# Softmax-attention stage: re-staged software pipeline with paired layer-norm loads, a vector-summed softmax denominator, resized pools, and later binding setup

A Trainium2 kernel in Tile, reviewed for correctness before it was run.

## The reference

~~~python
import numpy as np
import jax
import jax.numpy as jnp
def _softmax(x, axis=-1):
    return jax.nn.softmax(x, axis=axis)
def _gelu(x):
    return jax.nn.gelu(x, approximate=True)
def _silu(x):
    return jax.nn.silu(x)
def _sigmoid(x):
    return jax.nn.sigmoid(x)
def _layernorm(x, axis=-1, eps=1e-05):
    m = jnp.mean(x, axis=axis, keepdims=True)
    v = jnp.var(x, axis=axis, keepdims=True)
    return (x - m) / jnp.sqrt(v + eps)
def _scatter_add(tgt, idx, src, axis=0):
    return tgt.at[idx].add(src)
def _segment_sum(src, seg, n):
    return jax.ops.segment_sum(src, seg, n)
kernel_name = 'mk_hybrid_d1_jaxref_r4_d09ad8'
def setup_inputs(seed: int=0):
    np.random.seed(seed)
    _w = jnp.asarray
    def _L0_attn_a_setup():
        import jax, jax.numpy as jnp
        import numpy as np
        HEADS = 32
        key = jax.random.key(seed)
        ks = jax.random.split(key, 5)
        H = 1024
        B, S = (2, 512)
        w_scale = 1.0 / np.sqrt(H)
        return {'x': jax.random.normal(ks[0], (B, S, H), dtype=jnp.float32), 'attn_qkvw': jax.random.normal(ks[1], (H, 3 * H), dtype=jnp.float32) * w_scale, 'attn_qkvb': jax.random.normal(ks[2], (3 * H,), dtype=jnp.float32) * 0.02, 'attn_ow': jax.random.normal(ks[3], (H, H), dtype=jnp.float32) * w_scale, 'attn_ob': jax.random.normal(ks[4], (H,), dtype=jnp.float32) * 0.02}
    _L0_attn_a_in = _L0_attn_a_setup()
    def _L0_attn_b_setup():
        import jax, jax.numpy as jnp
        import numpy as np
        HDC_DIM = 1024
        N_HEADS = 4
        HEAD_DIM = HDC_DIM // N_HEADS
        def _ste_sign(w):
            alpha = jnp.mean(jnp.abs(w), axis=-1, keepdims=True)
            hard = alpha * jnp.sign(w)
            hard = jnp.where(hard == 0, alpha, hard)
            return jax.lax.stop_gradient(hard - w) + w
        key = jax.random.key(seed)
        kx, kq, kk, kv = jax.random.split(key, 4)
        B, T = (4, 512)
        x = jax.random.normal(kx, (B, T, HDC_DIM), dtype=jnp.float32)
        bv_q = jax.random.normal(kq, (N_HEADS, HEAD_DIM), dtype=jnp.float32) * 0.02
        bv_k = jax.random.normal(kk, (N_HEADS, HEAD_DIM), dtype=jnp.float32) * 0.02
        bv_v = jax.random.normal(kv, (N_HEADS, HEAD_DIM), dtype=jnp.float32) * 0.02
        return {'x': x, 'bv_q': bv_q, 'bv_k': bv_k, 'bv_v': bv_v}
    _L0_attn_b_in = _L0_attn_b_setup()
    def _L0_ffn_setup():
        import jax, jax.numpy as jnp
        import numpy as np
        IN_F = 1024
        OUT_F = 1024
        N_CLUSTERS = 64
        THRESHOLD = 0.01
        TEMPERATURE = 0.1
        BATCH, SEQ = (4, 512)
        key = jax.random.key(seed)
        k1, k2, k3, k4, k5 = jax.random.split(key, 5)
        s = 1.0 / np.sqrt(IN_F)
        return {'input': jax.random.normal(k1, (BATCH, SEQ, IN_F), dtype=jnp.float32), 'weight': jax.random.normal(k2, (OUT_F, IN_F), dtype=jnp.float32) * s, 'bias': jax.random.uniform(k3, (OUT_F,), dtype=jnp.float32, minval=-s, maxval=s), 'centroids': jax.random.normal(k4, (N_CLUSTERS, IN_F), dtype=jnp.float32) * s, 'assignments': jax.random.randint(k5, (OUT_F,), 0, N_CLUSTERS, dtype=jnp.int32)}
    _L0_ffn_in = _L0_ffn_setup()
    _d = {'L0_attn_a_x': _L0_attn_a_in['x'], 'L0_attn_a_attn_qkvw': _L0_attn_a_in['attn_qkvw'], 'L0_attn_a_attn_qkvb': _L0_attn_a_in['attn_qkvb'], 'L0_attn_a_attn_ow': _L0_attn_a_in['attn_ow'], 'L0_attn_a_attn_ob': _L0_attn_a_in['attn_ob'], 'L0_attn_b_bv_q': _L0_attn_b_in['bv_q'], 'L0_attn_b_bv_k': _L0_attn_b_in['bv_k'], 'L0_attn_b_bv_v': _L0_attn_b_in['bv_v'], 'L0_ffn_weight': _L0_ffn_in['weight'], 'L0_ffn_bias': _L0_ffn_in['bias'], 'L0_ffn_centroids': _L0_ffn_in['centroids'], 'L0_ffn_assignments': _L0_ffn_in['assignments']}
    _x0 = _d['L0_attn_a_x']
    _d['L0_attn_a_x'] = jax.random.normal(jax.random.fold_in(jax.random.key(seed), 1), (8, 512, 1024), dtype=_x0.dtype)
    del _x0
    return _d
def reference(L0_attn_a_x, L0_attn_a_attn_qkvw, L0_attn_a_attn_qkvb, L0_attn_a_attn_ow, L0_attn_a_attn_ob, L0_attn_b_bv_q, L0_attn_b_bv_k, L0_attn_b_bv_v, L0_ffn_weight, L0_ffn_bias, L0_ffn_centroids, L0_ffn_assignments):
    def _L0_attn_a_ref(x, attn_qkvw, attn_qkvb, attn_ow, attn_ob):
        import jax, jax.numpy as jnp
        import numpy as np
        HEADS = 32
        B, S, H = x.shape
        hd = H // HEADS
        scale = 1.0 / np.sqrt(hd)
        qkv = x @ attn_qkvw + attn_qkvb
        qkv = qkv.reshape(B, S, 3, HEADS, hd)
        q = jnp.transpose(qkv[:, :, 0], (0, 2, 1, 3))
        k = jnp.transpose(qkv[:, :, 1], (0, 2, 1, 3))
        v = jnp.transpose(qkv[:, :, 2], (0, 2, 1, 3))
        scores = jnp.einsum('bhqd,bhkd->bhqk', q, k) * scale
        probs = jax.nn.softmax(scores, axis=-1)
        ctx = jnp.einsum('bhqk,bhkd->bhqd', probs, v)
        ctx = jnp.transpose(ctx, (0, 2, 1, 3)).reshape(B, S, H)
        return ctx @ attn_ow + attn_ob
    def _L0_attn_b_ref(x, bv_q, bv_k, bv_v):
        import jax, jax.numpy as jnp
        import numpy as np
        HDC_DIM = 1024
        N_HEADS = 4
        HEAD_DIM = HDC_DIM // N_HEADS
        def _ste_sign(w):
            alpha = jnp.mean(jnp.abs(w), axis=-1, keepdims=True)
            hard = alpha * jnp.sign(w)
            hard = jnp.where(hard == 0, alpha, hard)
            return jax.lax.stop_gradient(hard - w) + w
        B, T, D = x.shape
        H, HD = (N_HEADS, HEAD_DIM)
        scale = HD ** (-0.5)
        q_bind = _ste_sign(bv_q)
        k_bind = _ste_sign(bv_k)
        v_bind = _ste_sign(bv_v)
        xh = x.reshape(B, T, H, HD)
        Q = xh * q_bind
        K = xh * k_bind
        V = xh * v_bind
        scores = jnp.einsum('bthd,bshd->bhts', Q, K) * scale
        causal = jnp.tril(jnp.ones((T, T), dtype=bool))
        attn = jnp.where(causal, jax.nn.sigmoid(scores * 4.0), 0.0)
        out = jnp.einsum('bhts,bshd->bthd', attn, V)
        return out.reshape(B, T, D)
    def _L0_ffn_ref(input, weight, bias, centroids, assignments):
        import jax, jax.numpy as jnp
        import numpy as np
        IN_F = 1024
        OUT_F = 1024
        N_CLUSTERS = 64
        THRESHOLD = 0.01
        TEMPERATURE = 0.1
        BATCH, SEQ = (4, 512)
        shape = input.shape
        x = input.reshape(-1, shape[-1])
        dots = jax.nn.softmax(x @ centroids.T / TEMPERATURE, axis=-1)
        hits = dots > THRESHOLD
        query_sel = jnp.any(hits, axis=1)
        cluster_sel = jnp.any(hits, axis=0)
        row_sel = cluster_sel[assignments]
        dense = x @ weight.T + bias
        out = jnp.where(query_sel[:, None] & row_sel[None, :], dense, jnp.zeros((), dense.dtype))
        return out.reshape(*shape[:-1], -1)
    x = L0_attn_a_x
    x = x + _L0_attn_a_ref(_layernorm(x, axis=-1), L0_attn_a_attn_qkvw, L0_attn_a_attn_qkvb, L0_attn_a_attn_ow, L0_attn_a_attn_ob)
    x = x + _L0_ffn_ref(_layernorm(x, axis=-1), L0_ffn_weight, L0_ffn_bias, L0_ffn_centroids, L0_ffn_assignments)
    x = x + _L0_attn_b_ref(_layernorm(x, axis=-1), L0_attn_b_bv_q, L0_attn_b_bv_k, L0_attn_b_bv_v)
    x = x + _L0_ffn_ref(_layernorm(x, axis=-1), L0_ffn_weight, L0_ffn_bias, L0_ffn_centroids, L0_ffn_assignments)
    return x
_drawn_inputs = setup_inputs
def setup_inputs(seed=0):
    import zlib
    import numpy as np
    out = dict(_drawn_inputs(seed))
    spreads = {}
    factors = {'L0_attn_b_bv_q': 64.0, 'L0_attn_b_bv_k': 64.0}
    for name, (base, spread) in spreads.items():
        noise = np.random.default_rng([zlib.crc32(name.encode()), seed]).standard_normal(out[name].shape)
        drawn = base * np.exp(spread * noise) if base else spread * noise
        out[name] = jnp.asarray(drawn.astype(out[name].dtype))
    for name, factor in factors.items():
        out[name] = (out[name] * factor).astype(out[name].dtype)
    return out
~~~

## The kernel before

This version passed the check below.

~~~python
from collections import deque
from contextlib import ExitStack
from functools import partial
import numpy as np
import concourse.bass as bass
import concourse.tile as tile
from concourse import mybir
from concourse.bass import ts
from concourse.masks import make_identity
from concourse._compat import with_exitstack
F32 = mybir.dt.float32
BF16 = mybir.dt.bfloat16
I32 = mybir.dt.int32
AF = mybir.ActivationFunctionType
ALU = mybir.AluOpType
AX = mybir.AxisListType
PSUM = bass.MemoryType.PSUM
DRAM = bass.MemoryType.DRAM
P = 128
B, S, H = 8, 512, 1024
NT = B * S
NC = H // P
TPB = S // P
NTILE = NT // P
HEADS_A, HD_A = 32, 32
GH = P // HD_A
SCALE_A = 1.0 / float(np.sqrt(HD_A))
HEADS_B, HD_B = 4, 256
SIG_SCALE = 4.0 * HD_B ** -0.5
NCL = 64
THRESHOLD = 0.01
INV_TEMP = 1.0 / 0.1
EPS = 1e-5
class Consts:
    def __init__(self, nc, pool):
        self.ident = pool.tile([P, P], F32, name="ident")
        make_identity(nc, self.ident)
        self.eps = pool.tile([P, 1], F32, name="eps")
        nc.vector.memset(self.eps, EPS)
        self.ones = pool.tile([P, P], F32, name="ones")
        nc.vector.memset(self.ones, 1.0)
def layernorm(nc, pool, cst, tiles, outs):
    n = len(tiles)
    mv = pool.tile([P, n, 2], F32, tag="ln_mv", name="ln_mv")
    for i, x in enumerate(tiles):
        st = pool.tile([P, 2, 6], F32, tag="ln_st", name="ln_st")
        for j in range(2):
            nc.vector.bn_stats(st[:, j, :], x[:, ts(j, H // 2)])
        nc.vector.bn_aggr(mv[:, i, :], st)
    rstd = pool.tile([P, n], F32, tag="ln_rstd", name="ln_rstd")
    nc.scalar.activation(rstd, mv[:, :, 1], AF.Sqrt, bias=cst.eps)
    nc.vector.reciprocal(rstd, rstd)
    for i, (x, o) in enumerate(zip(tiles, outs)):
        nc.vector.tensor_scalar(o, x, mv[:, i, 0:1], rstd[:, i : i + 1], ALU.subtract, ALU.mult)
def transpose_rows(nc, psum, cst, src, dst):
    for half in range(2):
        tp = psum.tile([P, 4, P], F32, tag="tp", name="tp")
        for j in range(4):
            nc.tensor.transpose(tp[:, j, :], src[:, ts(half * 4 + j, P)], cst.ident)
        if half == 0:
            nc.vector.tensor_copy(dst[:, 0:4, :], tp)
        else:
            nc.scalar.copy(dst[:, 4:8, :], tp)
class Filler:
    def __init__(self):
        self.queue, self.done = deque(), set()
    def add(self, pieces, mark=None):
        self.queue.extend(pieces)
        if mark is not None:
            self.queue.append((0.0, mark))
    def _run_one(self):
        weight, what = self.queue.popleft()
        if callable(what):
            what()
        else:
            self.done.add(what)
        return weight
    def total(self):
        return sum(w for w, _ in self.queue)
    def take(self, budget):
        while self.queue and budget > 1e-6:
            budget -= self._run_one()
    def until(self, mark):
        while mark not in self.done:
            self._run_one()
def softmax_attention(ctx, tc, cst, x, qkvw, qkvb, vb, ow, ob, x1):
    nc = tc.nc
    ctx = ctx.enter_context(ExitStack())
    def sb(name, bufs):
        return ctx.enter_context(tc.tile_pool(name=name, bufs=bufs, reuse_waits="tile"))
    def ps(name, bufs):
        return ctx.enter_context(tc.tile_pool(name=name, bufs=bufs, space=PSUM, reuse_waits="tile"))
    fixed, big, wpool, xpool, rpool = sb("a_fixed", 1), sb("a_big", 2), sb("a_w", 2), sb("a_x", 4), sb("a_r", 2)
    small, qkpool, vpool, ptp, tmp = sb("a_small", 4), sb("a_qk", 3), sb("a_v", 3), sb("a_pt", 2), sb("a_tmp", 2)
    ps_s, ps_a, ps_m = ps("a_ps_s", 1), ps("a_ps_a", 1), ps("a_ps_m", 2)
    qkvb_s = fixed.tile([P, 3 * NC], F32, name="qkvb_s")
    nc.sync.dma_start(qkvb_s, qkvb)
    vb_s = fixed.tile([P, H], F32, name="vb_s")
    ow_s = fixed.tile([P, NC, H], F32, name="ow_s")
    ob_s = fixed.tile([P, H], F32, name="ob_s")
    ident_h = fixed.tile([P, P], BF16, name="ident_h")
    nc.vector.tensor_copy(ident_h, cst.ident)
    ones_h = fixed.tile([P, P], BF16, name="ones_h")
    nc.vector.memset(ones_h, 1.0)
    parts = [fixed.tile([P, TPB, GH, HD_A], BF16, name=f"parts_{i}") for i in range(2)]
    for t in parts:
        nc.vector.memset(t, 0.0)
    w_view = qkvw.rearrange("(c p) n -> p c n", p=P)
    xTs, ctxTs, state = {}, {}, {}
    filler = Filler()
    def norm_tasks(b):
        xTs[b] = big.tile([P, NC, S], F32, tag="xT", name=f"xT_{b}")
        tiles = [xpool.tile([P, H], F32, tag="x", name=f"x_{b}_{i}") for i in range(TPB)]
        st = {}
        def load():
            for i, t in enumerate(tiles):
                nc.sync.dma_start(t, x[ts(b * TPB + i, P), :])
        def stats(i):
            if i == 0:
                st["mv"] = small.tile([P, TPB, 2], F32, tag="ln_mv", name="ln_mv")
            part = small.tile([P, 2, 6], F32, tag="ln_st", name="ln_st")
            for j in range(2):
                nc.vector.bn_stats(part[:, j, :], tiles[i][:, ts(j, H // 2)])
            nc.vector.bn_aggr(st["mv"][:, i, :], part)
        def root():
            st["rstd"] = small.tile([P, TPB], F32, tag="ln_rstd", name="ln_rstd")
            nc.scalar.activation(st["rstd"], st["mv"][:, :, 1], AF.Sqrt, bias=cst.eps)
            nc.vector.reciprocal(st["rstd"], st["rstd"])
        def scale(i):
            nc.vector.tensor_scalar(
                tiles[i], tiles[i], st["mv"][:, i, 0:1], st["rstd"][:, i : i + 1], ALU.subtract, ALU.mult
            )
        def half(i, k):
            def go():
                tp = ps_m.tile([P, 4, P], F32, tag="mm", name="tp")
                for j in range(4):
                    nc.tensor.transpose(tp[:, j, :], tiles[i][:, ts(k * 4 + j, P)], cst.ident)
                dst = xTs[b][:, ts(k, 4), ts(i, P)]
                if k == 0:
                    nc.vector.tensor_copy(dst, tp)
                else:
                    nc.scalar.copy(dst, tp)
            return go
        side = [load] + [partial(stats, i) for i in range(TPB)] + [root] + [partial(scale, i) for i in range(TPB)]
        return side, [(0.45, half(i, k)) for i in range(TPB) for k in range(2)]
    def load_weights(n):
        g = n % NC
        ws = []
        for t in range(3):
            w = wpool.tile([P, NC, P], F32, tag=f"w{t}", name=f"w{t}_{n}")
            nc.sync.dma_start(w, w_view[:, :, ts(t * NC + g, P)])
            ws.append(w)
        state[n] = {"w": ws}
    def project_pieces(n):
        b, g = divmod(n, NC)
        st, pieces = state[n], []
        def qk(t, c):
            def go():
                if c == 0:
                    st["acc"] = ps_m.tile([P, S], F32, tag="mm", name="mm")
                nc.tensor.matmul(st["acc"], st["w"][t][:, c, :], xTs[b][:, c, :], start=(c == 0), stop=(c == NC - 1))
                if c == NC - 1:
                    bias = qkvb_s[:, t * NC + g : t * NC + g + 1]
                    o = qkpool.tile([P, S], F32, tag=f"qk{t}", name=f"qk{t}_{n}")
                    if t == 0:
                        nc.vector.tensor_scalar(o, st["acc"], bias, SCALE_A, ALU.add, ALU.mult)
                    else:
                        nc.scalar.activation(o, st["acc"], AF.Identity, bias=bias)
                    st["q" if t == 0 else "k"] = o
            return go
        def v(i, half):
            def go():
                if i == 0 and half == 0:
                    st["acc"] = ps_m.tile([P, TPB, P], F32, tag="mm", name="mm")
                for c in range(half * 4, half * 4 + 4):
                    nc.tensor.matmul(
                        st["acc"][:, i, :], xTs[b][:, c, ts(i, P)], st["w"][2][:, c, :],
                        start=(c == 0), stop=(c == NC - 1),
                    )
                if i == TPB - 1 and half == 1:
                    o = vpool.tile([P, TPB, P], F32, tag="v", name=f"v_{n}")
                    bias = vb_s[:, ts(g, P)].unsqueeze(1).to_broadcast([P, TPB, P])
                    nc.vector.tensor_tensor(o, st["acc"], bias, ALU.add)
                    st["v"] = o
            return go
        for t in range(2):
            pieces += [(0.86, qk(t, c)) for c in range(NC)]
        pieces += [(0.87, v(i, half)) for i in range(TPB) for half in range(2)]
        return pieces
    def out_pieces(b, k):
        i, half = divmod(k, 2)
        st = {}
        def mm(c):
            def go():
                if c == 0:
                    if half == 0:
                        st["r"] = rpool.tile([P, H], F32, tag="r", name=f"r_{b}_{i}")
                        nc.sync.dma_start(st["r"], x[ts(b * TPB + i, P), :])
                        nc.gpsimd.tensor_tensor(st["r"], st["r"], ob_s, ALU.add)
                        state[("r", b, i)] = st["r"]
                    st["acc"] = ps_m.tile([P, S], F32, tag="mm", name="mm")
                nc.tensor.matmul(
                    st["acc"], ctxTs[b][:, c, ts(i, P)], ow_s[:, c, ts(half, S)], start=(c == 0), stop=(c == NC - 1)
                )
                if c == NC - 1:
                    r = state[("r", b, i)]
                    nc.vector.tensor_tensor(r[:, ts(half, S)], st["acc"], r[:, ts(half, S)], ALU.add)
                    if half == 1:
                        nc.gpsimd.dma_start(x1[b][ts(i, P), :], state.pop(("r", b, i)))
            return go
        return [(0.86, mm(c)) for c in range(NC)]
    def rows_step(n, qt):
        st = state[n]
        if qt == 0:
            st["nmax"] = small.tile([P, TPB, GH], F32, tag="nmax", name=f"nmax_{n}")
        sc = ps_s.tile([P, GH, S], F32, tag="sc", name="sc")
        for h in range(GH):
            rows = ts(h, HD_A)
            nc.tensor.matmul(sc[:, h, :], st["q"][rows, ts(qt, P)], st["k"][rows, :], start=True, stop=True)
        nc.vector.tensor_reduce(st["nmax"][:, qt, :], sc, AX.X, ALU.max, negate=True)
    def split_max(n):
        st = state[n]
        part, rest = parts[n % 2], small.tile([P, TPB, GH], F32, tag="rest", name="rest")
        nc.vector.tensor_copy(part[:, :, :, 0], st["nmax"])
        nc.vector.tensor_tensor(rest, st["nmax"], part[:, :, :, 0], ALU.subtract)
        nc.vector.tensor_copy(part[:, :, :, 1], rest)
        nc.vector.tensor_tensor(rest, rest, part[:, :, :, 1], ALU.subtract)
        nc.vector.tensor_copy(part[:, :, :, 2], rest)
    def turn_max(n):
        st = state[n]
        tp = ps_m.tile([P, TPB, P], BF16, tag="mm", name="tpm")
        for qt in range(TPB):
            nc.tensor.transpose(tp[:, qt, :], parts[n % 2][:, qt, :, :].rearrange("p h c -> p (h c)"), ident_h)
        st["shift"] = small.tile([P, S], BF16, tag="shift", name=f"shift_{n}")
        nc.scalar.copy(st["shift"], tp.rearrange("p t q -> p (t q)"))
    def keys_step(n, kt):
        st = state[n]
        sc = ps_s.tile([P, GH, S], F32, tag="sc", name="sc")
        for h in range(GH):
            rows = ts(h, HD_A)
            nc.tensor.matmul(sc[:, h, :], st["k"][rows, ts(kt, P)], st["q"][rows, :], start=True, stop=False)
        for h in range(GH):
            rows = ts(h, HD_A)
            nc.tensor.matmul(sc[:, h, :], ones_h[rows, :], st["shift"][rows, :], start=False, stop=True)
        pT = ptp.tile([P, GH, S], F32, tag="pT", name=f"pT_{n}_{kt}")
        nc.scalar.activation(pT, sc, AF.Exp)
        st["pT", kt] = pT
    def values_step(n, kt):
        st = state[n]
        if kt == 0:
            st["av"] = ps_a.tile([P, S], F32, tag="av", name="av")
            st["den"] = ps_a.tile([P, S], F32, tag="den", name="den")
        pT, ends = st.pop(("pT", kt)), dict(start=(kt == 0), stop=(kt == TPB - 1))
        for h in range(GH):
            rows = ts(h, HD_A)
            nc.tensor.matmul(st["av"][rows, :], st["v"][:, kt, rows], pT[:, h, :], **ends)
        for h in range(GH):
            nc.tensor.matmul(st["den"][ts(h, HD_A), :], cst.ones[:, :HD_A], pT[:, h, :], **ends)
    def normalize(n):
        b, g = divmod(n, NC)
        if g == 0:
            ctxTs[b] = big.tile([P, NC, S], F32, tag="ctxT", name=f"ctxT_{b}")
        st = state.pop(n)
        rden = tmp.tile([P, S], F32, tag="rden", name="rden")
        nc.vector.reciprocal(rden, st["den"])
        nc.vector.tensor_tensor(ctxTs[b][:, g, :], st["av"], rden, ALU.mult)
    units = B * NC
    side = deque()
    def between(share):
        if side:
            side.popleft()()
        filler.take(share)
    with tc.manual_schedule():
        load_weights(0)
        tasks, pieces = norm_tasks(0)
        for task in tasks + [piece for _, piece in pieces]:
            task()
        nc.sync.dma_start(vb_s, vb.partition_broadcast(P))
        load_weights(1)
        for n in range(2):
            for _, piece in project_pieces(n):
                piece()
            if n == 0:
                nc.sync.dma_start(ow_s, ow.rearrange("(c p) n -> p c n", p=P))
                nc.sync.dma_start(ob_s, ob.partition_broadcast(P))
            if n == 0:
                load_weights(2)
        for n in range(-1, units):
            b, g = divmod(n, NC)
            ahead = n + 2
            if n >= 0 and ahead + 1 < units:
                load_weights(ahead + 1)
            if n >= 0 and b + 1 < B:
                if g == 1:
                    tasks, turns = norm_tasks(b + 1)
                    side.extend(tasks)
                if g == 4:
                    filler.add(turns)
            if n >= 0 and ahead < units:
                filler.add(project_pieces(ahead), mark=ahead)
            m = n - 1
            if m >= NC:
                filler.add(out_pieces(m // NC - 1, m % NC))
            share = filler.total() / 8
            for i in range(TPB):
                if n + 1 < units:
                    rows_step(n + 1, i)
                if i == 0 and n >= 1:
                    values_step(n - 1, TPB - 1)
                    normalize(n - 1)
                between(share)
                if n >= 0:
                    keys_step(n, i)
                    if i > 0:
                        values_step(n, i - 1)
                if i == TPB - 1 and n + 1 < units:
                    split_max(n + 1)
                between(share)
            if ahead < units and n >= 0:
                filler.until(ahead)
            if n + 1 < units:
                turn_max(n + 1)
        values_step(units - 1, TPB - 1)
        normalize(units - 1)
        filler.add(out_pieces(B - 2, NC - 1))
        for k in range(NC):
            filler.add(out_pieces(B - 1, k))
        filler.take(1e9)
class Ffn:
    def __init__(self, ctx, tc, cst, wT, bias, cT, assign):
        self.tc, self.cst, self.assign = tc, cst, assign
        nc = tc.nc
        pool = ctx.enter_context(tc.tile_pool(name="f_fixed", bufs=1, reuse_waits="tile"))
        self.cT = pool.tile([P, NC, NCL], F32, name="cT_s")
        nc.sync.dma_start(self.cT, cT.rearrange("(c p) n -> p c n", p=P))
        self.wT = pool.tile([P, NC, H], F32, name="wT_s")
        for c in range(NC):
            nc.sync.dma_start(self.wT[:, c, :], wT[ts(c, P), :])
        self.bias = pool.tile([P, H], F32, name="fb_s")
        nc.sync.dma_start(self.bias, bias.partition_broadcast(P))
        self.row_sel = pool.tile([P, H], F32, name="row_sel")
        self.query_sel = pool.tile([P, NTILE], F32, name="query_sel")
        self.hits = pool.tile([P, NCL], F32, name="hits")
    def run(self, x, dense_tile, dense_done):
        nc, cst = self.tc.nc, self.cst
        with ExitStack() as ctx:
            def sb(name, bufs):
                return ctx.enter_context(self.tc.tile_pool(name=name, bufs=bufs, reuse_waits="tile"))
            def ps(name, bufs):
                return ctx.enter_context(self.tc.tile_pool(name=name, bufs=bufs, space=PSUM, reuse_waits="tile"))
            xpool, tpool, small = sb("f_x", 3), sb("f_xT", 2), sb("f_small", 4)
            ps_t, ps_g, ps_d = ps("f_ps_t", 2), ps("f_ps_g", 2), ps("f_ps_d", 4)
            for t in range(NTILE):
                xt = xpool.tile([P, H], F32, tag="x", name=f"fx_{t}")
                nc.sync.dma_start(xt, x[t // TPB][ts(t % TPB, P), :])
                layernorm(nc, small, cst, [xt], [xt])
                xT = tpool.tile([P, NC, P], F32, tag="xT", name=f"fxT_{t}")
                transpose_rows(nc, ps_t, cst, xt, xT)
                logits = ps_g.tile([P, NCL], F32, tag="g", name="logits")
                for c in range(NC):
                    nc.tensor.matmul(logits, xT[:, c, :], self.cT[:, c, :], start=(c == 0), stop=(c == NC - 1))
                nmax = small.tile([P, 1], F32, tag="nmax", name="nmax")
                nc.vector.tensor_reduce(nmax, logits, AX.X, ALU.max)
                nc.vector.tensor_scalar_mul(nmax, nmax, -INV_TEMP)
                e = small.tile([P, NCL], F32, tag="e", name="e")
                den = small.tile([P, 1], F32, tag="den", name="den")
                nc.scalar.activation(e, logits, AF.Exp, bias=nmax, scale=INV_TEMP, accum_out=den)
                nc.vector.reciprocal(den, den)
                nc.vector.tensor_scalar(e, e, den, THRESHOLD, ALU.mult, ALU.is_gt)
                nc.vector.tensor_reduce(self.query_sel[:, t : t + 1], e, AX.X, ALU.max)
                if t == 0:
                    nc.vector.tensor_copy(self.hits, e)
                else:
                    nc.vector.tensor_max(self.hits, self.hits, e)
                d = dense_tile(t)
                for half in range(2):
                    cols = ts(half, S)
                    acc = ps_d.tile([P, S], F32, tag="d", name="acc")
                    for c in range(NC):
                        nc.tensor.matmul(acc, xT[:, c, :], self.wT[:, c, cols], start=(c == 0), stop=(c == NC - 1))
                    nc.vector.tensor_tensor(d[:, cols], acc, self.bias[:, cols], ALU.add)
                dense_done(t, d)
            self._rows(xpool, small, ps_g, ps_d)
    def _rows(self, pool, small, ps_g, ps_d):
        nc = self.tc.nc
        cluster = small.tile([NCL, 1], I32, tag="iota", name="cluster")
        nc.gpsimd.iota(cluster, pattern=[[0, 1]], base=0, channel_multiplier=1)
        cluster_f = small.tile([NCL, 1], F32, tag="iota_f", name="cluster_f")
        nc.vector.tensor_copy(cluster_f, cluster)
        assign = pool.tile([NCL, H], I32, tag="x", name="assign")
        nc.sync.dma_start(assign, self.assign.partition_broadcast(NCL))
        one_hot = pool.tile([NCL, H], F32, tag="x", name="one_hot")
        nc.vector.tensor_copy(one_hot, assign)
        nc.vector.tensor_scalar(one_hot, one_hot, cluster_f, None, ALU.is_equal)
        count = ps_g.tile([NCL, P], F32, tag="g", name="count")
        nc.tensor.matmul(count, self.hits, self.cst.ones, start=True, stop=True)
        cluster_sel = small.tile([NCL, P], F32, tag="e", name="cluster_sel")
        nc.vector.tensor_scalar(cluster_sel, count, 0.0, None, ALU.is_gt)
        for half in range(2):
            acc = ps_d.tile([P, S], F32, tag="d", name="acc")
            nc.tensor.matmul(acc, cluster_sel, one_hot[:, ts(half, S)], start=True, stop=True)
            nc.vector.tensor_copy(self.row_sel[:, ts(half, S)], acc)
    def gate(self, t, d, x):
        nc = self.tc.nc
        nc.vector.scalar_tensor_tensor(d, d, self.query_sel[:, t : t + 1], self.row_sel, ALU.mult, ALU.mult)
        nc.gpsimd.tensor_tensor(x, x, d, ALU.add)
def ste_sign(nc, pool, w, n, name):
    parts = w.shape[0]
    alpha = pool.tile([parts, n], F32, name=f"alpha_{name}")
    nc.vector.tensor_reduce(alpha, w, AX.X, ALU.add, apply_absolute_value=True)
    nc.vector.tensor_scalar_mul(alpha, alpha, 1.0 / HD_B)
    hard = pool.tile([parts, n, HD_B], F32, name=f"hard_{name}")
    nc.vector.tensor_scalar(hard, w, 0.0, 2.0, ALU.is_ge, ALU.mult)
    for h in range(n):
        nc.vector.tensor_scalar(hard[:, h, :], hard[:, h, :], -1.0, alpha[:, h : h + 1], ALU.add, ALU.mult)
    nc.vector.tensor_tensor(hard, hard, w, ALU.subtract)
    nc.vector.tensor_tensor(hard, hard, w, ALU.add)
    return hard
def bindings(tc, cst, pool, bv_q, bv_k, bv_v):
    nc = tc.nc
    qk_bind = pool.tile([P, NC], F32, name="qk_bind")
    v_bind = pool.tile([P, HEADS_B, HD_B], F32, name="v_bind")
    with ExitStack() as ctx:
        prep = ctx.enter_context(tc.tile_pool(name="prep", bufs=1, reuse_waits="tile"))
        psum = ctx.enter_context(tc.tile_pool(name="prep_ps", bufs=2, space=PSUM, reuse_waits="tile"))
        binds = []
        for name, src in (("q", bv_q), ("k", bv_k)):
            w = prep.tile([HEADS_B, 1, HD_B], F32, name=f"w_{name}")
            nc.sync.dma_start(w[:, 0, :], src)
            binds.append(ste_sign(nc, prep, w, 1, name))
        qkb = prep.tile([HEADS_B, HD_B], F32, name="qkb")
        nc.vector.tensor_tensor(qkb, binds[0][:, 0, :], binds[1][:, 0, :], ALU.mult)
        for j in range(2):
            tp = psum.tile([P, HEADS_B], F32, tag="tp", name="tp")
            nc.tensor.transpose(tp, qkb[:, ts(j, P)], cst.ident[:HEADS_B, :HEADS_B])
            nc.vector.tensor_copy(qk_bind.rearrange("p (h j) -> p h j", j=2)[:, :, j], tp)
        w = prep.tile([P, HEADS_B, HD_B], F32, name="w_v")
        nc.sync.dma_start(w.rearrange("p h d -> p (h d)"), bv_v.rearrange("h d -> (h d)").partition_broadcast(P))
        nc.vector.tensor_copy(v_bind, ste_sign(nc, prep, w, HEADS_B, "v"))
    return qk_bind, v_bind.rearrange("p h d -> p (h d)")
def sigmoid_attention(ctx, tc, cst, ffn, x1, dense, qk_bind, v_bind, x3):
    nc = tc.nc
    ctx = ctx.enter_context(ExitStack())
    def sb(name, bufs):
        return ctx.enter_context(tc.tile_pool(name=name, bufs=bufs, reuse_waits="tile"))
    def ps(name, bufs):
        return ctx.enter_context(tc.tile_pool(name=name, bufs=bufs, space=PSUM, reuse_waits="tile"))
    big, kpool, apool, dpool, lpool, small = (
        sb("c_big", 2), sb("c_k", 1), sb("c_a", 3), sb("c_d", 2), sb("c_l", 2), sb("c_small", 4)
    )
    ps_t, ps_s, ps_o = ps("c_ps_t", 2), ps("c_ps_s", 3), ps("c_ps_o", 2)
    for b in range(B):
        x2 = big.tile([P, TPB, H], F32, tag="x2", name=f"x2_{b}")
        xT = big.tile([P, NC, S], F32, tag="xT", name=f"cxT_{b}")
        v = big.tile([P, TPB, H], F32, tag="v", name=f"cv_{b}")
        for i in range(TPB):
            t = b * TPB + i
            nc.sync.dma_start(x2[:, i, :], x1[b][ts(i, P), :])
            d = dpool.tile([P, H], F32, tag="d", name=f"d_{t}")
            nc.sync.dma_start(d, dense[b][ts(i, P), :])
            ffn.gate(t, d, x2[:, i, :])
            xn = lpool.tile([P, H], F32, tag="xn", name=f"xn_{t}")
            layernorm(nc, small, cst, [x2[:, i, :]], [xn])
            transpose_rows(nc, ps_t, cst, xn, xT[:, :, ts(i, P)])
            nc.gpsimd.tensor_tensor(v[:, i, :], xn, v_bind, ALU.mult)
        kT = kpool.tile([P, NC, S], F32, tag="kT", name=f"kT_{b}")
        for c in range(NC):
            nc.scalar.activation(kT[:, c, :], xT[:, c, :], AF.Copy, scale=qk_bind[:, c : c + 1])
        for hp in range(HEADS_B // 2):
            ats = []
            for h in (2 * hp, 2 * hp + 1):
                at = apool.tile([P, TPB, S], F32, tag="at", name=f"at_{b}_{h}")
                for i in range(TPB):
                    n = S - i * P
                    sc = ps_s.tile([P, S], F32, tag="sc", name="sc")
                    for c in range(2):
                        nc.tensor.matmul(
                            sc[:, :n], kT[:, 2 * h + c, ts(i, P)], xT[:, 2 * h + c, i * P :],
                            start=(c == 0), stop=(c == 1),
                        )
                    nc.scalar.activation(at[:, i, i * P :], sc[:, :n], AF.Sigmoid, scale=SIG_SCALE)
                    nc.gpsimd.affine_select(
                        out=at[:, i, ts(i, P)], in_=at[:, i, ts(i, P)], pattern=[[1, P]],
                        compare_op=ALU.is_ge, fill=0.0, base=0, channel_multiplier=-1,
                    )
                ats.append(at)
            cols = ts(hp, 2 * HD_B)
            for j in range(TPB):
                acc = ps_o.tile([P, 2, HD_B], F32, tag="o", name="acc")
                for k, at in enumerate(ats):
                    for i in range(j + 1):
                        nc.tensor.matmul(
                            acc[:, k, :], at[:, i, ts(j, P)], v[:, i, ts(2 * hp + k, HD_B)],
                            start=(i == 0), stop=(i == j),
                        )
                nc.vector.tensor_tensor(
                    x2[:, j, cols], acc.rearrange("p k d -> p (k d)"), x2[:, j, cols], ALU.add
                )
        for i in range(TPB):
            nc.gpsimd.dma_start(x3[b][ts(i, P), :], x2[:, i, :])
@with_exitstack
def block_kernel(ctx, tc, x, qkvw, qkvb, vb, ow, ob, bv_q, bv_k, bv_v, wT, fbias, cT, assign, out):
    nc = tc.nc
    const = ctx.enter_context(tc.tile_pool(name="const", bufs=1))
    dram = ctx.enter_context(tc.tile_pool(name="dram", bufs=1, space=DRAM))
    cst = Consts(nc, const)
    qk_bind, v_bind = bindings(tc, cst, const, bv_q, bv_k, bv_v)
    x1 = [dram.tile([S, H], F32, name=f"x1_{b}") for b in range(B)]
    dense = [dram.tile([S, H], F32, name=f"dense_{b}") for b in range(B)]
    x3 = [dram.tile([S, H], F32, name=f"x3_{b}") for b in range(B)]
    with ExitStack() as stage:
        softmax_attention(stage, tc, cst, x, qkvw, qkvb, vb, ow, ob, x1)
    ffn = Ffn(ctx, tc, cst, wT, fbias, cT, assign)
    with tc.tile_pool(name="b_dense", bufs=3, reuse_waits="tile") as dpool:
        ffn.run(
            x1,
            lambda t: dpool.tile([P, H], F32, tag="d", name=f"bd_{t}"),
            lambda t, d: nc.gpsimd.dma_start(dense[t // TPB][ts(t % TPB, P), :], d),
        )
    with ExitStack() as stage:
        sigmoid_attention(stage, tc, cst, ffn, x1, dense, qk_bind, v_bind, x3)
    with tc.tile_pool(name="d_dense", bufs=1, reuse_waits="tile") as dpool:
        kept = [dpool.tile([P, H], F32, tag=f"d{t}", name=f"dd_{t}") for t in range(NTILE)]
        ffn.run(x3, lambda t: kept[t], lambda t, d: None)
        with tc.tile_pool(name="d_x", bufs=4, reuse_waits="tile") as xpool:
            for t in range(NTILE):
                xt = xpool.tile([P, H], F32, tag="x", name=f"dx_{t}")
                nc.sync.dma_start(xt, x3[t // TPB][ts(t % TPB, P), :])
                ffn.gate(t, kept[t], xt)
                nc.scalar.dma_start(out[ts(t, P), :], xt)
def kernel(**inputs):
    import concourse.bacc as bacc
    from concourse.bass_utils import run_bass_kernel_spmd
    a = {k: np.asarray(v) for k, v in inputs.items()}
    arrays = {
        "x": a["L0_attn_a_x"].reshape(NT, H),
        "qkvw": a["L0_attn_a_attn_qkvw"],
        "qkvb": a["L0_attn_a_attn_qkvb"].reshape(3 * NC, P).T,
        "vb": a["L0_attn_a_attn_qkvb"][2 * H :],
        "ow": a["L0_attn_a_attn_ow"],
        "ob": a["L0_attn_a_attn_ob"],
        "bv_q": a["L0_attn_b_bv_q"],
        "bv_k": a["L0_attn_b_bv_k"],
        "bv_v": a["L0_attn_b_bv_v"],
        "wT": a["L0_ffn_weight"].T,
        "fbias": a["L0_ffn_bias"],
        "cT": a["L0_ffn_centroids"].T,
        "assign": a["L0_ffn_assignments"],
    }
    arrays = {f"in_{k}": np.ascontiguousarray(v) for k, v in arrays.items()}
    nc = bacc.Bacc("TRN2", target_bir_lowering=False, num_devices=1)
    args = [
        nc.dram_tensor(k, v.shape, mybir.dt.from_np(v.dtype), kind="ExternalInput").ap() for k, v in arrays.items()
    ]
    args.append(nc.dram_tensor("out_x", (NT, H), F32, kind="ExternalOutput").ap())
    with tile.TileContext(nc) as tc:
        block_kernel(tc, *args)
    r = run_bass_kernel_spmd(nc, [arrays], core_ids=[0])
    return r.results[0]["out_x"].reshape(B, S, H)
~~~

## The change

The rewrite removes tensor-engine work from the softmax attention loop. The four exponentiated score tiles of a unit are added on the vector engine, so one set of ones-matmuls replaces four for the denominator. Value matmuls run two key tiles at a time, the max transpose moves inside the filler work, and layer-norm rows for the next batch are loaded and turned in pairs. The space for the third `pT` buffer and the sum tile comes from a smaller `x` pool, fewer shift buffers, and allocating the bindings after the attention stage.

~~~diff
--- before.py
+++ after.py
@@ -89,10 +89,11 @@
     def sb(name, bufs):
         return ctx.enter_context(tc.tile_pool(name=name, bufs=bufs, reuse_waits="tile"))
     def ps(name, bufs):
         return ctx.enter_context(tc.tile_pool(name=name, bufs=bufs, space=PSUM, reuse_waits="tile"))
-    fixed, big, wpool, xpool, rpool = sb("a_fixed", 1), sb("a_big", 2), sb("a_w", 2), sb("a_x", 4), sb("a_r", 2)
-    small, qkpool, vpool, ptp, tmp = sb("a_small", 4), sb("a_qk", 3), sb("a_v", 3), sb("a_pt", 2), sb("a_tmp", 2)
+    fixed, big, wpool, xpool, rpool = sb("a_fixed", 1), sb("a_big", 2), sb("a_w", 2), sb("a_x", 2), sb("a_r", 2)
+    small, qkpool, vpool, ptp, tmp = sb("a_small", 4), sb("a_qk", 3), sb("a_v", 3), sb("a_pt", 3), sb("a_tmp", 1)
+    shiftp = sb("a_shift", 2)
     ps_s, ps_a, ps_m = ps("a_ps_s", 1), ps("a_ps_a", 1), ps("a_ps_m", 2)
     qkvb_s = fixed.tile([P, 3 * NC], F32, name="qkvb_s")
     nc.sync.dma_start(qkvb_s, qkvb)
     vb_s = fixed.tile([P, H], F32, name="vb_s")
@@ -109,41 +110,45 @@
     xTs, ctxTs, state = {}, {}, {}
     filler = Filler()
     def norm_tasks(b):
         xTs[b] = big.tile([P, NC, S], F32, tag="xT", name=f"xT_{b}")
-        tiles = [xpool.tile([P, H], F32, tag="x", name=f"x_{b}_{i}") for i in range(TPB)]
         st = {}
-        def load():
-            for i, t in enumerate(tiles):
-                nc.sync.dma_start(t, x[ts(b * TPB + i, P), :])
+        def load(i):
+            st[i] = xpool.tile([P, H], F32, tag="x", name=f"x_{b}_{i}")
+            nc.sync.dma_start(st[i], x[ts(b * TPB + i, P), :])
         def stats(i):
-            if i == 0:
-                st["mv"] = small.tile([P, TPB, 2], F32, tag="ln_mv", name="ln_mv")
+            if i % 2 == 0:
+                st["mv"] = small.tile([P, 2, 2], F32, tag="ln_mv", name="ln_mv")
             part = small.tile([P, 2, 6], F32, tag="ln_st", name="ln_st")
             for j in range(2):
-                nc.vector.bn_stats(part[:, j, :], tiles[i][:, ts(j, H // 2)])
-            nc.vector.bn_aggr(st["mv"][:, i, :], part)
+                nc.vector.bn_stats(part[:, j, :], st[i][:, ts(j, H // 2)])
+            nc.vector.bn_aggr(st["mv"][:, i % 2, :], part)
         def root():
-            st["rstd"] = small.tile([P, TPB], F32, tag="ln_rstd", name="ln_rstd")
+            st["rstd"] = small.tile([P, 2], F32, tag="ln_rstd", name="ln_rstd")
             nc.scalar.activation(st["rstd"], st["mv"][:, :, 1], AF.Sqrt, bias=cst.eps)
             nc.vector.reciprocal(st["rstd"], st["rstd"])
         def scale(i):
+            j = i % 2
             nc.vector.tensor_scalar(
-                tiles[i], tiles[i], st["mv"][:, i, 0:1], st["rstd"][:, i : i + 1], ALU.subtract, ALU.mult
+                st[i], st[i], st["mv"][:, j, 0:1], st["rstd"][:, j : j + 1], ALU.subtract, ALU.mult
             )
         def half(i, k):
             def go():
                 tp = ps_m.tile([P, 4, P], F32, tag="mm", name="tp")
                 for j in range(4):
-                    nc.tensor.transpose(tp[:, j, :], tiles[i][:, ts(k * 4 + j, P)], cst.ident)
+                    nc.tensor.transpose(tp[:, j, :], st[i][:, ts(k * 4 + j, P)], cst.ident)
                 dst = xTs[b][:, ts(k, 4), ts(i, P)]
                 if k == 0:
                     nc.vector.tensor_copy(dst, tp)
                 else:
                     nc.scalar.copy(dst, tp)
             return go
-        side = [load] + [partial(stats, i) for i in range(TPB)] + [root] + [partial(scale, i) for i in range(TPB)]
-        return side, [(0.45, half(i, k)) for i in range(TPB) for k in range(2)]
+        pairs = []
+        for i in (0, 2):
+            side = [partial(load, i), partial(load, i + 1), partial(stats, i), partial(stats, i + 1), root]
+            side += [partial(scale, i), partial(scale, i + 1)]
+            pairs.append((side, [(0.45, half(t, k)) for t in (i, i + 1) for k in range(2)]))
+        return pairs
     def load_weights(n):
         g = n % NC
         ws = []
         for t in range(3):
@@ -195,9 +200,9 @@
                 if c == 0:
                     if half == 0:
                         st["r"] = rpool.tile([P, H], F32, tag="r", name=f"r_{b}_{i}")
                         nc.sync.dma_start(st["r"], x[ts(b * TPB + i, P), :])
-                        nc.gpsimd.tensor_tensor(st["r"], st["r"], ob_s, ALU.add)
+                        nc.vector.tensor_tensor(st["r"], st["r"], ob_s, ALU.add)
                         state[("r", b, i)] = st["r"]
                     st["acc"] = ps_m.tile([P, S], F32, tag="mm", name="mm")
                 nc.tensor.matmul(
                     st["acc"], ctxTs[b][:, c, ts(i, P)], ow_s[:, c, ts(half, S)], start=(c == 0), stop=(c == NC - 1)
@@ -230,9 +235,9 @@
         st = state[n]
         tp = ps_m.tile([P, TPB, P], BF16, tag="mm", name="tpm")
         for qt in range(TPB):
             nc.tensor.transpose(tp[:, qt, :], parts[n % 2][:, qt, :, :].rearrange("p h c -> p (h c)"), ident_h)
-        st["shift"] = small.tile([P, S], BF16, tag="shift", name=f"shift_{n}")
+        st["shift"] = shiftp.tile([P, S], BF16, tag="shift", name=f"shift_{n}")
         nc.scalar.copy(st["shift"], tp.rearrange("p t q -> p (t q)"))
     def keys_step(n, kt):
         st = state[n]
         sc = ps_s.tile([P, GH, S], F32, tag="sc", name="sc")
@@ -244,19 +249,31 @@
             nc.tensor.matmul(sc[:, h, :], ones_h[rows, :], st["shift"][rows, :], start=False, stop=True)
         pT = ptp.tile([P, GH, S], F32, tag="pT", name=f"pT_{n}_{kt}")
         nc.scalar.activation(pT, sc, AF.Exp)
         st["pT", kt] = pT
-    def values_step(n, kt):
-        st = state[n]
-        if kt == 0:
+    def sum_step(n, kt):
+        st = state[n]
+        if kt == 1:
+            st["sum"] = tmp.tile([P, GH, S], F32, tag="sum", name="sum")
+        nc.vector.tensor_tensor(st["sum"], st["pT", 0] if kt == 1 else st["sum"], st["pT", kt], ALU.add)
+    def values_step(n, k):
+        st = state[n]
+        if k == 0:
             st["av"] = ps_a.tile([P, S], F32, tag="av", name="av")
-            st["den"] = ps_a.tile([P, S], F32, tag="den", name="den")
-        pT, ends = st.pop(("pT", kt)), dict(start=(kt == 0), stop=(kt == TPB - 1))
+        for kt in (2 * k, 2 * k + 1):
+            pT = st.pop(("pT", kt))
+            for h in range(GH):
+                rows = ts(h, HD_A)
+                nc.tensor.matmul(
+                    st["av"][rows, :], st["v"][:, kt, rows], pT[:, h, :], start=(kt == 0), stop=(kt == TPB - 1)
+                )
+    def sums(n):
+        st = state[n]
+        st["den"] = ps_a.tile([P, S], F32, tag="den", name="den")
         for h in range(GH):
-            rows = ts(h, HD_A)
-            nc.tensor.matmul(st["av"][rows, :], st["v"][:, kt, rows], pT[:, h, :], **ends)
-        for h in range(GH):
-            nc.tensor.matmul(st["den"][ts(h, HD_A), :], cst.ones[:, :HD_A], pT[:, h, :], **ends)
+            nc.tensor.matmul(
+                st["den"][ts(h, HD_A), :], cst.ones[:, :HD_A], st["sum"][:, h, :], start=True, stop=True
+            )
     def normalize(n):
         b, g = divmod(n, NC)
         if g == 0:
             ctxTs[b] = big.tile([P, NC, S], F32, tag="ctxT", name=f"ctxT_{b}")
@@ -270,58 +287,70 @@
         if side:
             side.popleft()()
         filler.take(share)
     with tc.manual_schedule():
-        load_weights(0)
-        tasks, pieces = norm_tasks(0)
-        for task in tasks + [piece for _, piece in pieces]:
-            task()
+        for tasks, pieces in norm_tasks(0):
+            for task in tasks + [piece for _, piece in pieces]:
+                task()
+            if 0 not in state:
+                load_weights(0)
         nc.sync.dma_start(vb_s, vb.partition_broadcast(P))
         load_weights(1)
         for n in range(2):
             for _, piece in project_pieces(n):
                 piece()
             if n == 0:
                 nc.sync.dma_start(ow_s, ow.rearrange("(c p) n -> p c n", p=P))
                 nc.sync.dma_start(ob_s, ob.partition_broadcast(P))
-            if n == 0:
                 load_weights(2)
-        for n in range(-1, units):
+        for i in range(TPB):
+            rows_step(0, i)
+        split_max(0)
+        for n in range(units):
             b, g = divmod(n, NC)
             ahead = n + 2
-            if n >= 0 and ahead + 1 < units:
+            if ahead + 1 < units:
                 load_weights(ahead + 1)
-            if n >= 0 and b + 1 < B:
-                if g == 1:
-                    tasks, turns = norm_tasks(b + 1)
-                    side.extend(tasks)
-                if g == 4:
-                    filler.add(turns)
-            if n >= 0 and ahead < units:
+            if b + 1 < B:
+                if g == 0:
+                    norms = norm_tasks(b + 1)
+                    side.extend(norms[0][0])
+                elif g == 2:
+                    filler.add(norms[0][1])
+                elif g == 3:
+                    side.extend(norms[1][0])
+                elif g == 5:
+                    filler.add(norms[1][1])
+            if ahead < units:
                 filler.add(project_pieces(ahead), mark=ahead)
-            m = n - 1
-            if m >= NC:
-                filler.add(out_pieces(m // NC - 1, m % NC))
+            if n - 1 >= NC:
+                filler.add(out_pieces((n - 1) // NC - 1, (n - 1) % NC))
             share = filler.total() / 8
             for i in range(TPB):
                 if n + 1 < units:
                     rows_step(n + 1, i)
-                if i == 0 and n >= 1:
-                    values_step(n - 1, TPB - 1)
+                if i == 0:
+                    between(share / 2)
+                    turn_max(n)
+                    between(share / 2)
+                else:
+                    between(share)
+                keys_step(n, i)
+                if i > 0:
+                    sum_step(n, i)
+                if i == 0 and n > 0:
+                    values_step(n - 1, 1)
+                    sums(n - 1)
                     normalize(n - 1)
+                if i == 2:
+                    values_step(n, 0)
                 between(share)
-                if n >= 0:
-                    keys_step(n, i)
-                    if i > 0:
-                        values_step(n, i - 1)
-                if i == TPB - 1 and n + 1 < units:
-                    split_max(n + 1)
-                between(share)
-            if ahead < units and n >= 0:
+            if n + 1 < units:
+                split_max(n + 1)
+            if ahead < units:
                 filler.until(ahead)
-            if n + 1 < units:
-                turn_max(n + 1)
-        values_step(units - 1, TPB - 1)
+        values_step(units - 1, 1)
+        sums(units - 1)
         normalize(units - 1)
         filler.add(out_pieces(B - 2, NC - 1))
         for k in range(NC):
             filler.add(out_pieces(B - 1, k))
@@ -503,14 +532,15 @@
     nc = tc.nc
     const = ctx.enter_context(tc.tile_pool(name="const", bufs=1))
     dram = ctx.enter_context(tc.tile_pool(name="dram", bufs=1, space=DRAM))
     cst = Consts(nc, const)
-    qk_bind, v_bind = bindings(tc, cst, const, bv_q, bv_k, bv_v)
     x1 = [dram.tile([S, H], F32, name=f"x1_{b}") for b in range(B)]
     dense = [dram.tile([S, H], F32, name=f"dense_{b}") for b in range(B)]
     x3 = [dram.tile([S, H], F32, name=f"x3_{b}") for b in range(B)]
     with ExitStack() as stage:
         softmax_attention(stage, tc, cst, x, qkvw, qkvb, vb, ow, ob, x1)
+    bind = ctx.enter_context(tc.tile_pool(name="bind", bufs=1))
+    qk_bind, v_bind = bindings(tc, cst, bind, bv_q, bv_k, bv_v)
     ffn = Ffn(ctx, tc, cst, wT, fbias, cT, assign)
     with tc.tile_pool(name="b_dense", bufs=3, reuse_waits="tile") as dpool:
         ffn.run(
             x1,
~~~

## The check

The check is the build for the chip, then a run in the instruction-level simulator with its race detector on. The run must end, and the outputs must be finite and agree with the reference within bounds. The ways it can end:

A. it passes
B. a data race: two accesses to the same memory (SBUF, PSUM or DRAM) that nothing orders, a PSUM bank conflict among them
C. a semaphore race: a wait that different increments can meet, or an increment or clear that is not ordered with a wait and can change what the wait sees
D. deadlock or hang: instructions wait on each other for ever, whether the build finds the cycle, the simulator stops, or the run times out
E. NaN or inf turns up in an output or on the way
F. wrong values: finite, but they differ from the reference by more than the check allows
G. a read of memory that was never written or still holds another tile's data, or an access out of bounds
H. the build refuses the kernel: no space, an operand or instruction that the hardware rules do not allow, or a check of the builder such as low-precision accumulation
I. the chip stops the program with an error

## The review, before the run

**SBUF space.** Changes per partition:
- `a_x` falls from 4 to 2 buffers (−8 KiB) and `a_pt` rises from 2 to 3 (+8 KiB).
- `a_tmp` goes from two `rden` (4 KiB) to one `rden` plus one `sum` (10 KiB), +6 KiB.
- `shift` goes from 4 to 2 buffers of 1 KiB (−2 KiB), and `v_bind` leaves `const` (−4 KiB).

The net is zero, with `qk_bind` gone as well. The total is about 203 KiB against roughly 208 usable. The later stages hold the same bytes as before.

**PSUM.** `sc` takes 4 banks, `av` and `den` 2, `mm` 2: all eight, unchanged.

**`pT`, three slots, four tiles per unit.** This is the tightest rotation.
- `keys_step(n, 2)` replaces `pT_{n-1}_3`, last read by `values_step(n - 1, 1)` at i=0.
- `keys_step(n, 3)` replaces `pT_n_0`, read by `sum_step(n, 1)` and by `values_step(n, 0)` at i=2, both earlier.
- `keys_step(n+1, 0)` replaces `pT_n_1`, also consumed at i=2.
- `keys_step(n+1, 1)` replaces `pT_n_2`, consumed at i=0 of that trip.

Every release precedes the write that needs it. `st["pT", 0]` is popped only at i=2, after its use at i=1.

**`sum`, `av`, `den`, one slot each.** `sum` of n is first written at i=1, after `sums(n - 1)` at i=0. `av` of n opens at i=2, after `normalize(n - 1)`. `den` of n-1 follows the previous trip's normalize. The `av` start flag fires only at kt=0 in each head's own quadrant. `den` is one start/stop matmul per quadrant.

**`mm`, two slots, with `turn_max` now inside the filler.** At most one filler accumulator is open, because evacuation sits in the piece that issues the last matmul. `tpm` takes the other slot and is copied out at once. It has its own bank, so its transposes cannot clear another group's written-bits.

**`x`, two slots.** Nine `between` calls per trip drain the seven side tasks queued at g=0 and at g=3. The turns added at g=2 precede the project mark, so `filler.until(ahead)` finishes them before `load(2)` runs at g=3. The g=5 turns finish before g=6 begins projecting the next batch. `st["mv"]` and `st["rstd"]` are replaced only after both scales of a pair.

**`v` and `qk`, three slots.** `v_{n+2}` reuses `v_{n-1}`, still read at i=0 of trip n. Its first write comes after 16 pieces of 0.86 and seven of 0.87. Only about one share (2.6 to 3.7) has been spent by then, so the read is issued first. `qk` of n-1 finished in the previous trip.

**Weights.** `load_weights(n + 3)` reuses n+1, which was fully projected in trip n-1 or the prologue.

**`ctxT`.** Batch b first writes in trip 8b+1. The last readers of batch b-2 are queued in trip 8b, whose shares sum to eight and drain the queue.

**`shift` and `parts`.** `split_max(n + 1)` writes the other parity from the one `turn_max(n)` reads. Two shift buffers suffice because only unit n's is read. The prologue supplies rows and `split_max(0)`.

**Residual add.** `r` plus `ob_s` moves to the vector engine. It waits for an earlier DMA, which may stall but makes no cycle.

**Bindings.** The `bind` pool uses default reuse settings over memory the attention pools released. The Tile dependency tracking must order that reuse. The pools are already closed and no consumer comes earlier.

**Numerics.** Adding the four tiles in fp32 and then contracting with ones gives the same denominator up to rounding. The max shift is unchanged.

**Least trusted place.** The three-slot `pT` rotation against the deferred value steps; the count above closes it. Next is the `bind` pool's default reuse.

Chances: A 92%, B 1%, C 1%, D 2%, E 0.5%, F 1%, G 1%, H 1%, I 0.5%.

Forecast: A

## The result

The version passed the check. It also gave the right result on a Trainium2 chip.

## Why

The build, the simulator run and a chip run agree that the version holds. No variant with a part left out was run, so the orderings below come from reading the code.

**`pT`, three slots for four tiles per unit.** The tightest moment is `keys_step(n, 2)`, where `pT_n_0` and `pT_n_1` are live and the third slot is needed. That slot last held `pT_{n-1}_3`, read by `values_step(n - 1, 1)` at i=0 of trip n, earlier in code. `keys_step(n, 3)` then takes the slot of `pT_n_0`. Its two readers stand earlier: `sum_step(n, 1)` at i=1, and `values_step(n, 0)` under `if i == 2:`. At i=0 of the next trip, `pT_n_2`, `pT_n_3` and `pT_{n+1}_0` again fill exactly three slots.

With `sb("a_pt", 2)`, or with `values_step(n, 0)` moved after `keys_step(n, 3)`, a new tile would need a slot whose holder still had a reader later in code. Not run.

**The denominator.** `st["pT", 0] if kt == 1 else st["sum"]` starts the sum from tiles 0 and 1, and trips 2 and 3 add the rest in fp32. The lookup is safe because `values_step(n, 0)` pops tile 0 only at i=2. The ones-matmul adds over partitions, so summing the key tiles first gives the same total up to rounding.

`sum` has one slot. `sums(n - 1)` reads it at i=0, before the write at i=1 for unit n. Moving `sums(n - 1)` past i=1 would leave the new sum waiting on a reader that comes later. Not run.

**PSUM.** Four banks for `sc`, two for `av` and `den`, two for `mm` make eight. `den` is now one `start=True, stop=True` matmul per head in its own 32 partitions. `av` sets its start flag only at `kt == 0`, again per head quadrant. `turn_max(n)` may fall inside an open filler accumulator, but it takes the other `mm` slot and so another bank. Sharing one bank would let its transposes clear the open group's written-bits.

**Input rows, two slots.** A trip has nine `between` calls: three at i=0 and two in each of the other three trips of the inner loop. Seven side tasks therefore finish in the trip that queues them. The turns queued at g=2 stand ahead of the project mark, so `filler.until(ahead)` runs them before g=3 loads the second pair. The g=5 turns finish before g=6, when `ahead` first belongs to batch b+1 and reads the new `xT`. Queuing the g=2 turns after the project pieces would lose the mark's guarantee and leave only the budget to drain them.

**`v`, three slots.** `v_{n+2}` takes the slot of `v_{n-1}`, read at i=0 of trip n. The write sits in the 24th project piece, after 13.76 + 6.09 of weight. Before the read only one share is spent, at most 29.4 / 8, about 3.7, plus a piece of overshoot per call.

**`shift` and `parts`.** `turn_max(n)` precedes `keys_step(n, 0)`, and `split_max(n + 1)` writes the other parity at the end of the trip.

**Space.** The main changes are −8, +8, +6, −2 and −4 KiB, which sum to zero. Moving `bindings` after the attention stage pays the last 4 KiB.

**Not settled.** How Tile orders the `bind` pool over the released attention memory is not shown, only that the result was right. The speed of the new schedule and the least slot counts that would still build are not shown either.

## On a chip

The chip run gave the right result, which supports this program on that run but not every timing of its engines. The Trainium skill's "PSUM — Partial Sum Buffer" page says that an accumulation group whose written-bits another group clears gives wrong numbers and no error, so comparing chip output with the reference is what tests the bank sharing there.

## The review in hindsight

The forecast was right. The deciding step was the `pT` count: each of the four key steps was matched to the tile three places earlier, and that tile's last reader was placed in code, for example "`keys_step(n, 3)` replaces `pT_n_0`, read by `sum_step(n, 1)` and by `values_step(n, 0)` at i=2, both earlier." The same treatment of `v`, with weights against shares, closed the case where filler work could overtake a deferred value step.

The nine `between` calls against seven side tasks, and the place of the turns before the mark, closed the two-slot `x` pool. The space sum also holds.

One item stayed open: "The Tile dependency tracking must order that reuse" rests on Tile rather than on a line of this code. It was marked among the least trusted places, and the pass agrees with it without showing the mechanism.

## What to carry to other kernels

When a consumer is deferred and pools are resized in the same change, list for each tile the one that takes its slot next, and place the last reader of the old before the first write of the new in code order. When work is spread by a budget, compare the weight spent before the read with the weight ahead of the overwriting piece, and find the mark that forces the rest. When an accumulation moves from PSUM to the vector engine, check that the first operand is still held when the sum starts and that the sum's own slot is read before its next write.
